# A change to a kernel

A Trainium2 kernel in Tile for eight cores. Each change is traced through the code before it is run; then its result is given, and at the end why.

## The inputs

From the reference program:

~~~python
kernel_name = 'mk_recurrent_d1_jaxref_r8_c84225'
_drawn_inputs = setup_float32
def setup_float32(seed: int=0):
    np.random.seed(seed)
    _w = jnp.asarray
    def _L0_attn_setup():
        import jax, jax.numpy as jnp
        import numpy as np
        H = 16
        EPS = 1e-12
        def _l2norm(t):
            n = jnp.sqrt(jnp.sum(t * t, axis=-1, keepdims=True))
            return t / jnp.maximum(n, EPS)
        key = jax.random.key(0)
        ks = jax.random.split(key, 7)
        B, L, D = (2, 256, 128)
        s = 0.02
        return {'x': jax.random.normal(ks[0], (B, L, D), dtype=jnp.float32), 'Wq': jax.random.normal(ks[1], (D, D), dtype=jnp.float32) * s, 'Wk': jax.random.normal(ks[2], (D, D), dtype=jnp.float32) * s, 'Wv': jax.random.normal(ks[3], (D, D), dtype=jnp.float32) * s, 'Wo': jax.random.normal(ks[4], (D, D), dtype=jnp.float32) * s, 'Wb': jax.random.normal(ks[5], (D, H), dtype=jnp.float32) * s, 'bb': jnp.zeros((H,), dtype=jnp.float32)}
    _L0_attn_in = _L0_attn_setup()
    def _L0_ffn_setup():
        import jax, jax.numpy as jnp
        import numpy as np
        B, S, D, F, E = (8, 128, 128, 512, 8)
        EPS = 1e-05
        key = jax.random.key(0)
        ks = jax.random.split(key, 4)
        s = 0.02
        return {'input_features': jax.random.normal(ks[0], (B, S, D), jnp.float32), 'centroids': jax.random.normal(ks[1], (E, D), jnp.float32) * 0.1, 'ln_g': jnp.ones((E, D), jnp.float32), 'ln_b': jnp.zeros((E, D), jnp.float32), 'w1': jax.random.normal(ks[2], (E, D, F), jnp.float32) * s, 'b1': jnp.zeros((E, F), jnp.float32), 'w2': jax.random.normal(ks[3], (E, F, D), jnp.float32) * s, 'b2': jnp.zeros((E, D), jnp.float32)}
    _L0_ffn_in = _L0_ffn_setup()
    _d = {'L0_attn_x': _L0_attn_in['x'], 'L0_attn_Wq': _L0_attn_in['Wq'], 'L0_attn_Wk': _L0_attn_in['Wk'], 'L0_attn_Wv': _L0_attn_in['Wv'], 'L0_attn_Wo': _L0_attn_in['Wo'], 'L0_attn_Wb': _L0_attn_in['Wb'], 'L0_attn_bb': _L0_attn_in['bb'], 'L0_ffn_centroids': _L0_ffn_in['centroids'], 'L0_ffn_ln_g': _L0_ffn_in['ln_g'], 'L0_ffn_ln_b': _L0_ffn_in['ln_b'], 'L0_ffn_w1': _L0_ffn_in['w1'], 'L0_ffn_b1': _L0_ffn_in['b1'], 'L0_ffn_w2': _L0_ffn_in['w2'], 'L0_ffn_b2': _L0_ffn_in['b2']}
    _x0 = _d['L0_attn_x']
    _d['L0_attn_x'] = jax.random.normal(jax.random.fold_in(jax.random.key(0), 1), (8, 512, 128), dtype=_x0.dtype)
    del _x0
    return _d
def setup_float32(seed=0):
    import zlib
    import numpy as np
    out = dict(_drawn_inputs(seed))
    spreads = {'L0_attn_bb': (0.0, 0.746),
     'L0_ffn_ln_g': (1.0, 0.6),
     'L0_ffn_ln_b': (0.0, 0.8),
     'L0_ffn_b1': (0.0, 0.8),
     'L0_ffn_b2': (0.0, 0.586)}
    factors = {'L0_attn_Wb': 5.661, 'L0_ffn_centroids': 3.4, 'L0_ffn_w1': 6.354, 'L0_ffn_w2': 4.988}
    for name, (base, spread) in spreads.items():
        noise = np.random.default_rng([zlib.crc32(name.encode()), seed]).standard_normal(out[name].shape)
        drawn = base * np.exp(spread * noise) if base else spread * noise
        out[name] = jnp.asarray(drawn.astype(out[name].dtype))
    for name, factor in factors.items():
        out[name] = (out[name] * factor).astype(out[name].dtype)
    return out
def setup_inputs():
    return {k: jnp.asarray(v).astype(jnp.bfloat16) for k, v in setup_float32(0).items()}
~~~

## The kernel

This version passes the check below.

~~~python
import numpy as np
import ml_dtypes
import concourse.bass as bass
from concourse import mybir
from concourse.replica_groups import PhysicalAddress, get_dma_mask_from_physical, logical_to_physical_core_id
F32 = mybir.dt.float32
BF = mybir.dt.bfloat16
FH = mybir.dt.float16
I32 = mybir.dt.int32
I16 = mybir.dt.int16
ALU = mybir.AluOpType
ACT = mybir.ActivationFunctionType
AX = mybir.AxisListType
EPS = 1e-5
NT = 4
NE = 8
CAP = 112
HACT = (0, 3, 4, 7)
WARM = (6, 36)
ORDER = [
    3, 0, 1, 10, 229, 223, 4, 15, 5, 16, 6, 2, 17, 11, 7, 18, 8, 12, 19, 9, 86, 57, 58, 85, 13, 59, 90, 64,
    89, 14, 60, 88, 93, 87, 75, 61, 20, 92, 65, 62, 91, 76, 63, 21, 22, 23, 97, 77, 24, 94, 66, 95, 25, 103,
    26, 70, 96, 27, 67, 28, 104, 107, 29, 68, 30, 102, 108, 113, 31, 69, 32, 33, 105, 106, 34, 35, 71, 83, 98,
    36, 109, 37, 38, 72, 39, 84, 110, 111, 114, 40, 73, 41, 99, 42, 43, 112, 44, 118, 45, 46, 47, 48, 49, 50,
    138, 119, 150, 151, 140, 120, 139, 122, 152, 74, 124, 161, 160, 78, 153, 126, 142, 157, 154, 79, 123, 162,
    125, 158, 159, 147, 127, 121, 148, 51, 52, 53, 54, 149, 55, 56, 100, 141, 173, 101, 115, 116, 155, 129,
    117, 174, 128, 156, 80, 244, 137, 245, 143, 131, 81, 233, 134, 237, 246, 230, 82, 247, 130, 224, 136, 133,
    178, 231, 144, 235, 132, 175, 135, 211, 179, 239, 168, 187, 176, 202, 212, 215, 199, 170, 213, 216, 177,
    203, 180, 225, 248, 188, 226, 200, 240, 227, 166, 241, 232, 189, 228, 236, 242, 164, 243, 181, 145, 190,
    234, 201, 191, 146, 167, 214, 238, 169, 217, 192, 171, 218, 250, 182, 249, 254, 204, 163, 165, 221, 251,
    219, 193, 183, 205, 194, 185, 252, 206, 197, 172, 253, 198, 209, 195, 207, 184, 220, 208, 196, 222, 210,
    186
]
BANKS = [
    0, 1, 3, 2, 4, 5, 7, 6, 1, 1, 7, 6, 5, 3, 0, 3, 4, 2, 1, 6, 0, 2, 3, 4, 4, 1, 5, 3, 5, 7, 7, 2, 0, 6, 2,
    6, 1, 1, 5, 3, 7, 3, 0, 2, 1
]
ASSIGN = {106: 'V', 131: 'V', 132: 'V', 136: 'V', 142: 'V', 143: 'G', 159: 'V', 160: 'G', 161: 'V', 162: 'V', 164: 'G',
          165: 'G', 168: 'G', 169: 'G', 180: 'G', 253: 'V'}
def input_shard_spec():
    return {"L0_attn_x": (("core_a", "core_b", "hbm"), None, None)}
def _consts():
    p = np.arange(128)
    bf = {}
    bf["center"] = np.eye(128) - 1.0 / 128
    bf["triu"] = p[:, None] <= p[None, :]
    bf["row01"] = np.repeat((p[:, None] < 2), 128, axis=1)
    cb = np.zeros((128, 32))
    cb[0] = np.tile(512 * (np.arange(8) - 4), 4)
    cb[1] = -1
    bf["cbase"] = cb
    bf["bones"] = p[:, None] // 8 == p[None, :] // 8
    bf["bones32"] = (p[:, None] // 8) % 4 == np.arange(32)[None, :] // 8
    bf["bones16"] = p[:, None] // 8 == np.arange(16).reshape(4, 4).T.reshape(1, 16)
    bf["causal"] = p[:, None] % 32 <= np.arange(32)[None, :]
    f32 = {}
    f32["eps"] = np.repeat(np.array([[EPS, EPS * EPS]]), 128, axis=0)
    f32["hm4"] = (p[:, None] // 8) % 4 == np.arange(4)[None, :]
    f32["sidx"] = p[:, None] + 512 * (np.arange(8)[None, :] - 4)
    return bf, f32
def _pack(nc, pool):
    bf, f32 = _consts()
    off, cols, o = {}, [], 0
    for d, dt, npdt in ((f32, F32, np.float32), (bf, BF, ml_dtypes.bfloat16)):
        for k, v in d.items():
            raw = np.ascontiguousarray(np.asarray(v, dtype=np.float32).astype(npdt)).view(np.uint16)
            off[k] = (o, raw.shape[1], dt)
            o += raw.shape[1]
            cols.append(raw)
    dram = nc.inline_tensor(np.ascontiguousarray(np.concatenate(cols, axis=1)).view(ml_dtypes.bfloat16), name="consts")
    t = pool.tile([128, o], BF, name="consts_sb")
    return dram, t, {k: (t[:, a:a + n].bitcast(F32) if dt == F32 else t[:, a:a + n]) for k, (a, n, dt) in off.items()}
class _Bank:
    count = 0
    def __init__(self, pool, dt, idx):
        self.pool, self.dt, self.idx, self.t = pool, dt, idx, None
    def __getitem__(self, key):
        if self.t is None:
            b = BANKS[self.idx]
            self.t = self.pool.tile([128, 512 if self.dt == F32 else 1024], self.dt, tag=f"b{b}", name=f"p{self.idx}", bufs=1)
        return self.t[key]
def kernel(tc, ins, outs):
    nc = tc.nc
    out = outs[0]
    V, S, G, T = nc.vector, nc.scalar, nc.gpsimd, nc.tensor
    x_d = ins["L0_attn_x"]
    ops, ALTS = [], {}
    pid = nc.sync.partition_id()
    nbank = [0]
    with tc.sbuf_pool(name="sb", bufs=1) as sb, tc.psum_pool(name="ps", bufs=1) as pp:
        def op(fn):
            ops.append(fn)
        def opx(**alts):
            alts = {k: v if isinstance(v, tuple) else (0.0, v) for k, v in alts.items()}
            ALTS[len(ops)] = {k: v[0] for k, v in alts.items()}
            ops.append(alts[ASSIGN.get(len(ops), next(iter(alts)))][1])
        def bank(dt=F32):
            nbank[0] += 1
            return _Bank(pp, dt, nbank[0] - 1)
        def tile(shape, dt, name):
            return sb.tile(shape, dt, name=name)
        def r4(ap):
            return ap.rearrange("p (i d) -> p i d", i=NT)
        op(lambda: S.preload_act_table_set("natural_log_exp_and_others"))
        ones = tile([128, 128], BF, "ones")
        op(lambda: V.memset(ones[:], 1.0))
        ident = tile([128, 128], BF, "ident")
        op(lambda: G.affine_select(out=ident[:], in_=ones[:], compare_op=ALU.is_equal, fill=0.0, base=0, pattern=[[-1, 128]], channel_multiplier=1))
        xt = tile([128, NT, 128], BF, "xt")
        op(lambda: nc.sync.dma_start(out=xt[:], in_=x_d[0, :, :].rearrange("(p i) d -> p i d", i=NT)))
        cent = tile([8, 128], BF, "cent")
        op(lambda: nc.scalar.dma_start(out=cent[:], in_=ins["L0_ffn_centroids"][:, :]))
        cdram, ctile, C = _pack(nc, sb)
        op(lambda: nc.sync.dma_start(out=ctile[:], in_=cdram[:, :]))
        W = {}
        for k, eng in (("Wq", nc.scalar), ("Wk", nc.sync), ("Wv", nc.scalar)):
            W[k] = tile([128, 128], BF, k)
            op(lambda k=k, eng=eng: eng.dma_start(out=W[k][:], in_=ins["L0_attn_" + k][:, :]))
        wb = tile([128, 16], BF, "wb")
        op(lambda: nc.sync.dma_start(out=wb[:], in_=ins["L0_attn_Wb"][:, :]))
        gb = tile([16, 128], BF, "gb")
        b1b = tile([128, 512], BF, "b1b")
        bb = tile([128, 16], BF, "bb")
        b2b = tile([128, NE, 128], BF, "b2b")
        op(lambda: V.memset(bb[:], 0.0))
        op(lambda: G.dma_start(out=gb[0:8, :], in_=ins["L0_ffn_ln_g"][:, :]))
        op(lambda: G.dma_start(out=gb[8:16, :], in_=ins["L0_ffn_ln_b"][:, :]))
        op(lambda: nc.scalar.dma_start(out=b1b[0:8, :], in_=ins["L0_ffn_b1"][:, :]))
        op(lambda: nc.sync.dma_start(out=bb[0:1, :], in_=ins["L0_attn_bb"][:].unsqueeze(0)))
        w1 = [tile([128, 4, 512], BF, f"w1_{i}") for i in range(2)]
        w2 = [tile([128, 4, 4, 128], BF, f"w2_{i}") for i in range(2)]
        srow = tile([128, 512], FH, "srow")
        sloth = tile([128, NT], FH, "sloth")
        sdram = nc.dram_tensor("slots", [512], FH, kind="Internal")
        pd = bank()
        for n, m in ((4, WARM[0]), (1, WARM[1])):
            for _ in range(m):
                op(lambda n=n: T.matmul(pd[:, 0:128 * n], ones[:], ones[:].unsqueeze(1).broadcast_to([128, n, 128]), start=True, stop=True))
        every = tile([128, 8, 512], BF, "every")
        rank = tile([128, NT, 8], I32, "rank")
        op(lambda: G.iota(rank[:], pattern=[[0, NT], [-1, 8]], base=7, channel_multiplier=0))
        iota = tile([128, 8, CAP], I16, "iota")
        op(lambda: G.iota(iota[:], pattern=[[512, 8], [1, CAP]], base=-2048, channel_multiplier=0))
        pc = bank(BF)
        op(lambda: T.transpose(pc[:, 0:8], cent[:], ident[0:8, 0:8]))
        cTb = tile([128, 8], BF, "cTb")
        op(lambda: V.tensor_copy(cTb[:], pc[:, 0:8]))
        pcc = bank()
        op(lambda: T.matmul(pcc[:, 0:8], C["center"], cTb[:], start=True, stop=True))
        cT = tile([128, 16], BF, "cT")
        op(lambda: V.tensor_copy(cT[:, 0:8], pcc[:, 0:8]))
        op(lambda: V.tensor_tensor(cT[:, 8:16], pcc[:, 0:8], cT[:, 0:8], op=ALU.subtract))
        pxt = bank(BF)
        op(lambda: [T.transpose(pxt[:, i * 128:(i + 1) * 128], xt[:, i, :], ident[:]) for i in range(NT)])
        xT = tile([128, 512], BF, "xT")
        opx(S=(.478, lambda: S.copy(xT[:], pxt[:, 0:512])), V=(.33, lambda: V.tensor_copy(xT[:], pxt[:, 0:512])))
        pa = bank()
        def f_aff():
            r = []
            for i in range(NT):
                r.append(T.matmul(pa[:, i * 8:i * 8 + 8], xT[:, i * 128:(i + 1) * 128], cT[:, 0:8], start=True, stop=False))
                r.append(T.matmul(pa[:, i * 8:i * 8 + 8], xT[:, i * 128:(i + 1) * 128], cT[:, 8:16], start=False, stop=True))
            return r
        op(f_aff)
        key = tile([128, NT, 8], F32, "key")
        op(lambda: V.scalar_tensor_tensor(key[:].bitcast(I32), pa[:, 0:32].bitcast(I32).rearrange("p (i e) -> p i e", e=8), -8, rank[:],
                                          op0=ALU.bitwise_and, op1=ALU.bitwise_or))
        amax = tile([128, NT], F32, "amax")
        op(lambda: V.reduce_max(amax[:], key[:], axis=AX.X))
        oh = tile([128, NT, 8], BF, "oh")
        op(lambda: V.tensor_tensor(oh[:], key[:], amax[:].unsqueeze(2).broadcast_to([128, NT, 8]), op=ALU.is_equal))
        ohf = oh[:].rearrange("p i e -> p (i e)")
        pcum = bank()
        op(lambda: T.matmul(pcum[:, 0:32], C["row01"], C["cbase"], start=True, stop=True, skip_group_check=True))
        def f_cum():
            r = [T.matmul(pcum[:, 0:32], C["triu"], ohf, start=False, stop=True, skip_group_check=True)]
            for k in range(1, NT):
                r.append(T.matmul(pcum[:, 8 * k:32], ones[:], ohf[:, 0:32 - 8 * k], start=False, stop=True, skip_group_check=True))
            return r
        op(f_cum)
        tmp = tile([128, NT, 8], F32, "tmp")
        op(lambda: V.tensor_tensor(tmp[:], pcum[:, 0:32].rearrange("p (i e) -> p i e", e=8), oh[:], op=ALU.mult))
        slot = tile([128, NT], F32, "slot")
        op(lambda: V.reduce_sum(slot[:], tmp[:], axis=AX.X))
        op(lambda: V.tensor_copy(sloth[:], slot[:]))
        for i in range(2):
            op(lambda i=i: nc.sync.dma_start(out=w1[i][:], in_=ins["L0_ffn_w1"][4 * i:4 * i + 4].rearrange("e d f -> d e f")))
            if i == 0:
                op(lambda: nc.sync.dma_start(out=w2[0][:], in_=ins["L0_ffn_w2"][0:4].rearrange("e (p c) d -> p e c d", c=4)))
        op(lambda: nc.sync.dma_start(out=sdram[:].rearrange("(p i) -> p i", i=NT), in_=sloth[:]))
        op(lambda: nc.sync.dma_start(out=w2[1][:], in_=ins["L0_ffn_w2"][4:8].rearrange("e (p c) d -> p e c d", c=4)))
        op(lambda: nc.sync.dma_start(out=srow[:], in_=sdram[:].unsqueeze(0).broadcast_to([128, 512])))
        op(lambda: nc.sync.dma_start(out=b2b[:].rearrange("p e d -> p (e d)"), in_=ins["L0_ffn_b2"][:, :].flatten().unsqueeze(0).broadcast_to([128, 1024])))
        W["Wo"] = tile([128, 128], BF, "Wo")
        op(lambda: nc.sync.dma_start(out=W["Wo"][:], in_=ins["L0_attn_Wo"][:, :]))
        pcnt = bank()
        op(lambda: [T.matmul(pcnt[:, 0:8], ones[:], oh[:, i, :], start=(i == 0), stop=(i == NT - 1)) for i in range(NT)])
        cnt = tile([128, 1], I32, "cnt")
        op(lambda: V.reduce_max(cnt[:], pcnt[:, 0:8], axis=AX.X))
        st = tile([128, NT, 6], F32, "st")
        mv = tile([128, NT, 2], F32, "mv")
        for i in range(NT):
            op(lambda i=i: V.bn_stats(st[:, i, :], xt[:, i, :]))
        for i in range(NT):
            op(lambda i=i: V.bn_aggr(mv[:, i, :], st[:, i, :]))
        ln0, ln1, rr = tile([128, NT], F32, "ln0"), tile([128, NT], F32, "ln1"), tile([128, NT], F32, "rr")
        for s in (slice(0, 2), slice(2, 4)):
            op(lambda s=s: S.activation(ln0[:, s], mv[:, s, 1], ACT.Ln, bias=C["eps"][:, 0:1]))
            op(lambda s=s: S.activation(rr[:, s], ln0[:, s], ACT.Exp, scale=-0.5))
        op(lambda: S.activation(ln1[:], mv[:, :, 1], ACT.Ln, bias=C["eps"][:, 1:2], scale=1.0 + EPS))
        alpha = tile([128, NT], F32, "alpha")
        ia = tile([128, NT], F32, "ia")
        op(lambda: V.tensor_tensor(alpha[:], amax[:], rr[:], op=ALU.mult))
        op(lambda: S.activation(ia[:], alpha[:], ACT.Exp, scale=-1.0))
        op(lambda: V.tensor_scalar(ia[:], ia[:], 1.0, 1e30, op0=ALU.add, op1=ALU.min))
        op(lambda: V.reciprocal(alpha[:], ia[:]))
        xn = tile([128, NT, 128], BF, "xn")
        nmr = tile([128, NT], F32, "nmr")
        op(lambda: V.scalar_tensor_tensor(nmr[:, 2:4], mv[:, 2:4, 0], -1.0, rr[:, 2:4], op0=ALU.mult, op1=ALU.mult))
        for i in range(NT):
            on_v = (.223, lambda i=i: V.tensor_scalar(xn[:, i, :], xt[:, i, :], mv[:, i, 0:1], rr[:, i:i + 1], op0=ALU.subtract, op1=ALU.mult))
            if i < 2:
                opx(V=on_v)
            else:
                opx(S=(.33, lambda i=i: S.activation(xn[:, i, :], xt[:, i, :], ACT.Identity, bias=nmr[:, i:i + 1], scale=rr[:, i:i + 1])), V=on_v)
        xnT = tile([128, 512], BF, "xnT")
        for i in range(0, NT, 2):
            pxn = bank(BF)
            for q in range(2):
                op(lambda i=i, q=q, pxn=pxn: T.transpose(pxn[:, q * 128:(q + 1) * 128], xn[:, i + q, :], ident[:]))
            def f_xnT(f, i=i, pxn=pxn):
                return f(xnT[:].rearrange("p (t i) -> p i t", i=NT)[:, i:i + 2, :], pxn[:, 0:256].rearrange("p (i t) -> p i t", i=2))
            opx(S=(.264, lambda f=f_xnT: f(S.copy)), V=(.33, lambda f=f_xnT: f(V.tensor_copy)))
        ratio = tile([128, NT], F32, "ratio")
        op(lambda: V.tensor_tensor(ratio[:], ln1[:], ln0[:], op=ALU.subtract))
        op(lambda: S.activation(ratio[:], ratio[:], ACT.Exp, scale=-0.5))
        xna = tile([128, NT, 128], BF, "xna")
        op(lambda: G.tensor_tensor(xna[:], xn[:], ia[:].unsqueeze(2).broadcast_to([128, NT, 128]), op=ALU.mult))
        pg = bank(BF)
        op(lambda: T.transpose(pg[:, 0:16], gb[:, :], ident[0:16, 0:16]))
        gbT = tile([128, 16], F32, "gbT")
        op(lambda: V.tensor_copy(gbT[:], pg[:, 0:16]))
        P = tile([128, NT, NE * CAP], BF, "P")
        for i in range(NT):
            op(lambda i=i: V.tensor_scalar(P[:, i, :], iota[:].rearrange("p e s -> p (e s)"), slot[:, i:i + 1], ratio[:, i:i + 1], op0=ALU.is_equal, op1=ALU.mult))
        xg = tile([128, NE, CAP], BF, "xg")
        pgx = [bank(), bank()]
        for i in range(NT):
            for q in range(2):
                op(lambda i=i, q=q: T.matmul(pgx[q][:, 0:4 * CAP], xn[:, i, :], P[:, i, q * 4 * CAP:(q + 1) * 4 * CAP], start=(i == 0), stop=(i == NT - 1)))
        for e in range(NE):
            def f_xg(on_act, e=e, px=pgx[e // 4]):
                src = px[:, (e % 4) * CAP:(e % 4 + 1) * CAP]
                if on_act:
                    return S.activation(xg[:, e, :], src, ACT.Identity, bias=gbT[:, 8 + e:9 + e], scale=gbT[:, e:e + 1])
                return V.tensor_scalar(xg[:, e, :], src, gbT[:, e:e + 1], gbT[:, 8 + e:9 + e], op0=ALU.mult, op1=ALU.add)
            opx(S=(.33, lambda f=f_xg: f(True)), V=(.305, lambda f=f_xg: f(False)))
        fq, fk = bank(), bank()
        qn, kn = tile([128, 512], BF, "qn"), tile([128, 512], BF, "kn")
        sqq, sqk = tile([128, 512], BF, "sqq"), tile([128, 512], BF, "sqk")
        op(lambda: T.matmul(fk[:], W["Wk"][:], xnT[:], start=True, stop=True))
        op(lambda: T.matmul(fq[:], W["Wq"][:], xnT[:], start=True, stop=True))
        opx(S=(.478, lambda: S.copy(kn[:], fk[:])), V=(.6, lambda: V.tensor_copy(kn[:], fk[:])))
        opx(S=(.478, lambda: S.copy(qn[:], fq[:])), V=(.6, lambda: V.tensor_copy(qn[:], fq[:])))
        opx(S=(.478, lambda: S.activation(sqk[:], kn[:], ACT.Square)), V=(.335, lambda: V.tensor_tensor(sqk[:], kn[:], kn[:], op=ALU.mult)),
            G=(1.1, lambda: G.tensor_tensor(sqk[:], kn[:], kn[:], op=ALU.mult)))
        opx(S=(.478, lambda: S.activation(sqq[:], qn[:], ACT.Square)), V=(.335, lambda: V.tensor_tensor(sqq[:], qn[:], qn[:], op=ALU.mult)),
            G=(1.1, lambda: G.tensor_tensor(sqq[:], qn[:], qn[:], op=ALU.mult)))
        pq2, pk2 = bank(), bank()
        rq = tile([128, 512], F32, "rq")
        op(lambda: T.matmul(pq2[:], C["bones"], sqq[:], start=True, stop=True))
        op(lambda: S.activation(rq[:], pq2[:], ACT.Ln))
        op(lambda: S.activation(rq[:], rq[:], ACT.Exp, scale=-0.5))
        op(lambda: [T.matmul(pk2[:, i * 16:(i + 1) * 16], sqk[:, i * 128:(i + 1) * 128], C["bones16"], start=True, stop=True) for i in range(NT)])
        rk = tile([128, 64], F32, "rk")
        op(lambda: S.activation(rk[:], pk2[:, 0:64], ACT.Ln))
        op(lambda: S.activation(rk[:], rk[:], ACT.Exp, scale=-0.5))
        pv, pb = bank(), bank()
        def f_beta():
            r = []
            for i in range(NT):
                r.append(T.matmul(pb[:, i * 16:(i + 1) * 16], xnT[:, i * 128:(i + 1) * 128], wb[:].rearrange("p (g j) -> p j g", j=4), start=True, stop=False))
                r.append(T.matmul(pb[:, i * 16:(i + 1) * 16], C["row01"], bb[:].rearrange("p (g j) -> p j g", j=4), start=False, stop=True))
            return r
        op(f_beta)
        op(lambda: [T.matmul(pv[:, i * 128:(i + 1) * 128], xnT[:, i * 128:(i + 1) * 128], W["Wv"][:].rearrange("p (g j d) -> p j d g", j=4, d=8), start=True, stop=True) for i in range(NT)])
        bs = tile([128, 64], F32, "bs")
        op(lambda: S.activation(bs[:], pb[:, 0:64], ACT.Exp, scale=-1.0))
        op(lambda: S.activation(bs[:], bs[:], ACT.Ln, bias=1.0))
        op(lambda: S.activation(bs[:], bs[:], ACT.Exp, scale=-1.0))
        op(lambda: V.scalar_tensor_tensor(bs[:], rk[:], 1e12, bs[:], op0=ALU.min, op1=ALU.mult))
        vt = tile([128, NT, 32, 4], BF, "vt")
        op(lambda: V.tensor_tensor(vt[:].rearrange("p i (j d) g -> p (i j) d g", d=8), pv[:].rearrange("p (a d g) -> p a d g", d=8, g=4),
                                   bs[:].rearrange("p (a g) -> p a g", g=4).unsqueeze(2).broadcast_to([128, 16, 8, 4]), op=ALU.mult))
        ptk = bank(BF)
        op(lambda: [T.transpose(ptk[:, i * 128:(i + 1) * 128], kn[:, i * 128:(i + 1) * 128], ident[:]) for i in range(NT)])
        kt = tile([128, NT, 128], BF, "kt")
        opx(S=(.478, lambda: S.copy(kt[:].rearrange("p i d -> p (i d)"), ptk[:, 0:512])), V=(.33, lambda: V.tensor_copy(kt[:].rearrange("p i d -> p (i d)"), ptk[:, 0:512])))
        kx = tile([128, 16, 4, 32], BF, "kx")
        for j in range(4):
            kxj = {k: (d, lambda j=j, eng=eng: eng.tensor_scalar(kx[:, :, j, :], kn[:].rearrange("p (c t) -> p c t", t=32), C["hm4"][:, j:j + 1], None, op0=ALU.mult))
                   for k, d, eng in (("V", .263, V), ("G", 1.55, G))}
            opx(S=(.5, lambda j=j: S.mul(kx[:, :, j, :], kn[:].rearrange("p (c t) -> p c t", t=32), C["hm4"][:, j:j + 1])), **kxj)
        PT = tile([128, NE, 512], BF, "PT")
        for e in range(NE):
            opx(**{k: (d, lambda e=e, eng=eng: eng.tensor_scalar(PT[0:CAP, e, :], srow[0:CAP, :], C["sidx"][0:CAP, e:e + 1], None, op0=ALU.is_equal))
                   for k, d, eng in (("V", .263, V), ("G", 1.534, G))})
        pf = [bank(), bank()]
        for q in range(2):
            op(lambda q=q: T.matmul(pf[q][:, 0:256], ident[:], xna[:, 2 * q:2 * q + 2, :].rearrange("p i d -> p (i d)"), start=True, stop=True, skip_group_check=True))
        def f_pf(ee, i):
            return T.matmul(pf[i // 2][:, (i % 2) * 128:(i % 2) * 128 + 128], PT[0:CAP, ee, :].rearrange("s (t i) -> s i t", i=NT)[:, i, :], o[0:CAP, ee, :], start=False, stop=True, skip_group_check=True)
        h = tile([128, NE, 4 * CAP], BF, "h")
        o = tile([128, NE, 128], BF, "o")
        po2 = None
        def f_w1(ph, e):
            r = []
            for c in range(4):
                cs = slice(c * CAP, (c + 1) * CAP)
                r.append(T.matmul(ph[:, cs], w1[e // 4][:, e % 4, :].rearrange("d (f c) -> d c f", c=4)[:, c, :], xg[:, e, :], start=True, stop=True))
            return r
        pb1 = bank(BF)
        op(lambda: [T.transpose(pb1[:, c * 8:c * 8 + 8], b1b[:].rearrange("e (f c) -> e c f", c=4)[0:8, c, :], ident[0:8, 0:8]) for c in range(4)])
        b1T = tile([128, 4, 8], F32, "b1T")
        op(lambda: V.tensor_copy(b1T[:].rearrange("p c e -> p (c e)"), pb1[:, 0:32]))
        def f_h(e, ph):
            return [S.activation(h[:, e, c * CAP:(c + 1) * CAP], ph[:, c * CAP:(c + 1) * CAP], ACT.Relu, bias=b1T[:, c, e:e + 1]) for c in range(4)]
        for e in range(NE):
            ph = bank()
            op(lambda e=e, ph=ph: f_w1(ph, e))
            if e in HACT:
                op(lambda e=e, ph=ph: f_h(e, ph))
            else:
                op(lambda e=e, ph=ph: V.tensor_tensor(h[:, e, :].rearrange("p (c s) -> p c s", c=4), ph[:, 0:4 * CAP].rearrange("p (c s) -> p c s", c=4),
                                                      b1T[:, :, e:e + 1].broadcast_to([128, 4, CAP]), op=ALU.add))
                opx(**{k: (d, lambda e=e, eng=eng: eng.tensor_scalar(h[:, e, :], h[:, e, :], 0.0, None, op0=ALU.max)) for k, d, eng in (("V", .18, V), ("G", 1.35, G))})
            if e % 2 == 0:
                po2 = bank()
            oo = (e % 2) * 128
            op(lambda e=e, po2=po2, oo=oo: [T.matmul(po2[0:CAP, oo:oo + 128], h[:, e, c * CAP:(c + 1) * CAP], w2[e // 4][:, e % 4, c, :],
                                                     start=(c == 0), stop=(c == 3)) for c in range(4)])
            if e % 2 == 1:
                def f_o(e=e, po2=po2):
                    ov = o[0:CAP, e - 1:e + 1, :].rearrange("p e d -> p (e d)")
                    return V.tensor_tensor(ov, po2[0:CAP, 0:256], b2b[0:CAP, e - 1:e + 1, :].rearrange("p e d -> p (e d)"), op=ALU.add)
                op(f_o)
                for ee in (e - 1, e):
                    for q in range(2):
                        op(lambda ee=ee, q=q: [f_pf(ee, i) for i in (2 * q, 2 * q + 1)])
        vdram = nc.dram_tensor("values", [512, 128], BF, kind="Internal")
        vx = tile([128, 16, 32, 4], BF, "vx")
        op(lambda: V.memset(vx[:], 0.0))
        op(lambda: nc.sync.dma_start(out=vdram[:, :].rearrange("(i p) f -> p i f", i=NT), in_=vt[:].rearrange("p i a g -> p i (a g)")))
        for j in range(4):
            op(lambda j=j: nc.sync.dma_start(out=vx[32 * j:32 * j + 32, :, 8 * j:8 * j + 8, :].rearrange("t c a g -> t c (a g)"), in_=vdram[:, 32 * j:32 * j + 32].rearrange("(c t) f -> t c f", t=32)))
        sf = tile([128, 8, 32], BF, "sf")
        zero = tile([128, 128], BF, "zero")
        op(lambda: V.memset(zero[:], 0.0))
        bk = bank()
        def f_st():
            r = [T.matmul(bk[:, 0:32], zero[:], zero[:, 0:32], start=True, stop=True, skip_group_check=True)]
            todo = [(128, s, i) for s in range(2, 8) for i in range(s // 2)] + [(64, s, s // 2) for s in range(1, 8, 2)]
            for n, s, i in todo:
                for g in range(4):
                    gs_ = slice(32 * g, 32 * g + 32)
                    r.append(T.matmul(bk[gs_, s * 32:(s + 1) * 32], kt[0:n, i, gs_], vt[0:n, i, :, g], start=False, stop=True,
                                      tile_position=(0, 32 * g), skip_group_check=True))
            return r
        op(f_st)
        op(lambda: V.tensor_tensor(sf[:, 1:8, :], bk[:, 32:256].rearrange("p (s d) -> p s d", d=32), C["bones32"].unsqueeze(1).broadcast_to([128, 7, 32]), op=ALU.mult))
        sm = tile([128, 4, 16, 32], BF, "sm")
        so = tile([128, 4, 8, 32], BF, "so")
        for g in range(4):
            psc, pso = bank(), bank()
            rows = slice(32 * g, 32 * g + 32)
            op(lambda g=g, rows=rows, psc=psc: [T.matmul(psc[:, c * 32:(c + 1) * 32], kx[rows, c, :, :], qn[rows, c * 32:(c + 1) * 32],
                                                         start=True, stop=True, tile_position=(32 * g, 0)) for c in range(16)])
            op(lambda g=g, rows=rows, pso=pso: [T.matmul(pso[:, b * 32:(b + 1) * 32], kx[rows, 2 * b, :, :], qn[rows, b * 64 + 32:b * 64 + 64],
                                                         start=True, stop=True, tile_position=(32 * g, 0)) for b in range(8)])
            op(lambda g=g, psc=psc: V.tensor_tensor(sm[:, g, :, :], psc[:].rearrange("p (c l) -> p c l", c=16),
                                                    C["causal"].unsqueeze(1).broadcast_to([128, 16, 32]), op=ALU.mult))
            opx(S=(.264, lambda g=g, pso=pso: S.copy(so[:, g, :, :].rearrange("p b l -> p (b l)"), pso[:, 0:256])),
                V=(.335, lambda g=g, pso=pso: V.tensor_copy(so[:, g, :, :].rearrange("p b l -> p (b l)"), pso[:, 0:256])))
        po = bank()
        def f_po():
            r = [T.matmul(po[:, 0:64], zero[:], zero[:, 0:64], start=True, stop=True, skip_group_check=True)]
            for s in range(1, 8):
                for g in range(4):
                    gs_ = slice(32 * g, 32 * g + 32)
                    r.append(T.matmul(po[gs_, s * 64:(s + 1) * 64], sf[gs_, s, :], qn[gs_, s * 64:(s + 1) * 64], start=False, stop=True,
                                      tile_position=(32 * g, 32 * g), skip_group_check=True))
            return r
        op(f_po)
        def f_av():
            r = []
            for c in range(16):
                for g in range(4):
                    r.append(T.matmul(po[32 * g:32 * g + 32, c * 32:(c + 1) * 32], vx[:, c, :, g], sm[:, g, c, :],
                                      start=False, stop=True, tile_position=(0, 32 * g), skip_group_check=True))
            return r
        op(f_av)
        def f_av2():
            r = []
            for b in range(8):
                for g in range(4):
                    r.append(T.matmul(po[32 * g:32 * g + 32, b * 64 + 32:b * 64 + 64], vx[:, 2 * b, :, g], so[:, g, b, :],
                                      start=False, stop=True, tile_position=(0, 32 * g), skip_group_check=True))
            return r
        op(f_av2)
        oT = tile([128, 512], BF, "oT")
        op(lambda: V.scalar_tensor_tensor(oT[:], rq[:], 1e12, po[:], op0=ALU.min, op1=ALU.mult))
        pS = bank()
        op(lambda: [T.matmul(pS[:, i * 128:(i + 1) * 128], oT[:].rearrange("p (t i) -> p i t", i=NT)[:, i, :], W["Wo"][:], start=True, stop=True) for i in range(NT)])
        sv = tile([128, 512], BF, "sv")
        opx(S=(.478, lambda: S.copy(sv[:], pS[:])), V=(.6, lambda: V.tensor_copy(sv[:], pS[:])))
        op(lambda: S.preload_act_table_set("silu_and_others"))
        with tc.manual_schedule():
            for k in (ORDER or range(len(ops))):
                ops[k]()
        gs = tile([128, NT, 128], BF, "gs")
        mine = tile([128, NT, 128], BF, "mine")
        def combine():
            for q in range(2):
                hs = slice(2 * q, 2 * q + 2)
                for i in range(2 * q, 2 * q + 2):
                    S.activation(gs[:, i, :], pf[i // 2][:, (i % 2) * 128:(i % 2) * 128 + 128], ACT.Silu, scale=alpha[:, i:i + 1])
                for i in range(2 * q, 2 * q + 2):
                    V.tensor_tensor(gs[:, i, :], gs[:, i, :], r4(sv[:])[:, i, :], op=ALU.mult)
                V.tensor_tensor(mine[:, hs, :], gs[:, hs, :], xt[:, hs, :], op=ALU.add)
        most = nc.values_load(cnt[0:1, 0:1], min_val=0, max_val=NT * 128)
        free = [f"b{b}" for b in range(8) if b not in [BANKS[p.idx] for p in pf]]
        sk, ik = tile([128, NT], F32, "sk"), tile([128, NE], F32, "ik")
        def spill(n, dt=F32):
            return pp.tile([128, 512 if dt == F32 else 1024], dt, tag=free[n], name=f"spill{n}", bufs=1)
        with tc.If(most > CAP) as overflow:
            for k in range(1, -(-NT * 128 // CAP)):
                G.tensor_scalar(sk[:], slot[:], -float(CAP * k), None, op0=ALU.add)
                G.tensor_scalar(ik[:], C["sidx"], float(CAP * k), None, op0=ALU.add)
                for i in range(NT):
                    G.tensor_scalar(P[:, i, :], iota[:].rearrange("p e s -> p (e s)"), sk[:, i:i + 1], ratio[:, i:i + 1], op0=ALU.is_equal, op1=ALU.mult)
                for e in range(NE):
                    G.tensor_scalar(PT[0:CAP, e, :], srow[0:CAP, :], ik[0:CAP, e:e + 1], None, op0=ALU.is_equal)
                for q in range(2):
                    px = spill(q)
                    for i in range(NT):
                        T.matmul(px[:, 0:4 * CAP], xn[:, i, :], P[:, i, q * 4 * CAP:(q + 1) * 4 * CAP], start=(i == 0), stop=(i == NT - 1))
                    for e in range(4 * q, 4 * q + 4):
                        S.activation(xg[:, e, :], px[:, (e % 4) * CAP:(e % 4 + 1) * CAP], ACT.Identity, bias=gbT[:, 8 + e:9 + e], scale=gbT[:, e:e + 1])
                for e in range(NE):
                    ph, po2 = spill(2 + e % 2), spill(4 + e % 2)
                    f_w1(ph, e)
                    f_h(e, ph)
                    for c in range(4):
                        T.matmul(po2[0:CAP, 0:128], h[:, e, c * CAP:(c + 1) * CAP], w2[e // 4][:, e % 4, c, :], start=(c == 0), stop=(c == 3))
                    S.copy(o[0:CAP, e, :], po2[0:CAP, 0:128])
                    G.tensor_tensor(o[0:CAP, e, :], o[0:CAP, e, :], b2b[0:CAP, e, :], op=ALU.add)
                    for i in range(NT):
                        f_pf(e, i)
            combine()
        with overflow.Else():
            combine()
        with tc.collective(replica_groups=[list(range(8))], shared_outs=[every[:]], sems=2) as cc_:
            for arm in tc.SwitchCoreId([mybir.EngineType.Pool], n=256):
                me = arm.logical % 8
                def phys(r):
                    return logical_to_physical_core_id((arm.logical - me + r) % 128, arm.node_id_4, trn_type="TRN2")
                dst = phys(0)
                if me:
                    pa_ = PhysicalAddress.from_phys(dst)
                    for q in range(2):
                        cc_.remote_dma(every[:, me, q * 256:(q + 1) * 256], mine[:, 2 * q:2 * q + 2, :].rearrange("p i d -> p (i d)"), remote_sem=cc_.sems[q],
                                       pid=pa_.pnc, routing_id=pa_.rid, dma_engine_mask=get_dma_mask_from_physical(phys(me), dst))
                else:
                    n = sum(bin(get_dma_mask_from_physical(phys(r), dst)).count("1") for r in range(1, 8))
                    cc_.wait_entry_barrier(synchronizes=[every[:]])
                    for q in range(2):
                        cc_.wait_inc(cc_.sems[q], n, acquire=[every[:, 1:8, q * 256:(q + 1) * 256]])
        with tc.If(pid == 0):
            for q in range(2):
                nc.sync.dma_start(out=out[0].rearrange("(p i) d -> p i d", i=NT)[:, 2 * q:2 * q + 2, :], in_=mine[:, 2 * q:2 * q + 2, :])
            for q in range(2):
                nc.sync.dma_start(out=out[1:8].rearrange("r (p i) d -> p r (i d)", i=NT)[:, :, q * 256:(q + 1) * 256], in_=every[:, 1:8, q * 256:(q + 1) * 256])
~~~

## The check

Each version is built for the chip and then run in the instruction-level simulator with its race detector on. The run must end, and the outputs must be finite and agree with the reference within bounds. A version can fail by a data race, a semaphore race, a deadlock, NaN or inf, wrong values, a read of memory that it has not written, or a refusal by the build. The simulator fills memory that was never written with NaN and refuses most reads of bytes that still belong to an earlier tile. Tile gives a tile its slot at its first write; tiles of one tag take their slots in the order in which the code first writes them, while other ready work may be reordered; a deadlock over slots is found when the kernel is built.

## Change 1, to the kernel above

~~~diff
--- before.py
+++ after.py
@@ -14,29 +14,12 @@
 EPS = 1e-5
 NT = 4
 NE = 8
-CAP = 112
+CAP = 64
 HACT = (0, 3, 4, 7)
 WARM = (6, 36)
-ORDER = [
-    3, 0, 1, 10, 229, 223, 4, 15, 5, 16, 6, 2, 17, 11, 7, 18, 8, 12, 19, 9, 86, 57, 58, 85, 13, 59, 90, 64,
-    89, 14, 60, 88, 93, 87, 75, 61, 20, 92, 65, 62, 91, 76, 63, 21, 22, 23, 97, 77, 24, 94, 66, 95, 25, 103,
-    26, 70, 96, 27, 67, 28, 104, 107, 29, 68, 30, 102, 108, 113, 31, 69, 32, 33, 105, 106, 34, 35, 71, 83, 98,
-    36, 109, 37, 38, 72, 39, 84, 110, 111, 114, 40, 73, 41, 99, 42, 43, 112, 44, 118, 45, 46, 47, 48, 49, 50,
-    138, 119, 150, 151, 140, 120, 139, 122, 152, 74, 124, 161, 160, 78, 153, 126, 142, 157, 154, 79, 123, 162,
-    125, 158, 159, 147, 127, 121, 148, 51, 52, 53, 54, 149, 55, 56, 100, 141, 173, 101, 115, 116, 155, 129,
-    117, 174, 128, 156, 80, 244, 137, 245, 143, 131, 81, 233, 134, 237, 246, 230, 82, 247, 130, 224, 136, 133,
-    178, 231, 144, 235, 132, 175, 135, 211, 179, 239, 168, 187, 176, 202, 212, 215, 199, 170, 213, 216, 177,
-    203, 180, 225, 248, 188, 226, 200, 240, 227, 166, 241, 232, 189, 228, 236, 242, 164, 243, 181, 145, 190,
-    234, 201, 191, 146, 167, 214, 238, 169, 217, 192, 171, 218, 250, 182, 249, 254, 204, 163, 165, 221, 251,
-    219, 193, 183, 205, 194, 185, 252, 206, 197, 172, 253, 198, 209, 195, 207, 184, 220, 208, 196, 222, 210,
-    186
-]
-BANKS = [
-    0, 1, 3, 2, 4, 5, 7, 6, 1, 1, 7, 6, 5, 3, 0, 3, 4, 2, 1, 6, 0, 2, 3, 4, 4, 1, 5, 3, 5, 7, 7, 2, 0, 6, 2,
-    6, 1, 1, 5, 3, 7, 3, 0, 2, 1
-]
-ASSIGN = {106: 'V', 131: 'V', 132: 'V', 136: 'V', 142: 'V', 143: 'G', 159: 'V', 160: 'G', 161: 'V', 162: 'V', 164: 'G',
-          165: 'G', 168: 'G', 169: 'G', 180: 'G', 253: 'V'}
+ASSIGN = {}
+ORDER = None
+BANKS = [0] * 400
 def input_shard_spec():
     return {"L0_attn_x": (("core_a", "core_b", "hbm"), None, None)}
 def _consts():
~~~

### Trace

1. The diff, hunk by hunk. There is one hunk with four parts.
   - `CAP = 112` becomes 64. It touches `iota`, `P`, `xg`, `h`, the rows `0:CAP` of `PT`, `o` and `po2`, the columns `4*CAP` of `pgx` and `ph`, the test `most > CAP`, and the trip count of the overflow loop.
   - `ASSIGN` becomes empty, so every `opx` takes its first alternative.
   - `ORDER` becomes None, so `ORDER or range(len(ops))` issues the ops in the order in which the code appends them.
   - `BANKS = [0] * 400`, so every `_Bank` takes tag `b0` with `bufs=1`. `free` is computed from it.

2. CAP, shapes. `iota` is [128, 8, 64] and runs from -2048 to 4*512-512+63 = 1599, which fits int16. `P` is [128, 4, 512], and `xg` is [128, 8, 64]. In `pgx`, `px[:, 0:256]` in fp32 is 1 KiB of the 2 KiB bank. `h` has 4*64 = 256 columns per expert, and `ph[:, 0:256]` fits. `po2[0:64, 0:256]` fits. All SBUF tiles that depend on CAP shrink, so no space question arises.

3. CAP, values. Does a token with slot 64 or above get lost? Slots are `512*(e-4) + position`, and 512 tokens over 8 experts average 64, so `most > 64` is nearly certain. The overflow arm then runs k = 1 to 7, since -(-512//64) = 8. Trip k=1 compares `slot - 64` with `iota` and covers positions 64..127. A middle trip, k=4, covers 256..319. The last, k=7, covers 448..511. A shifted position outside 0..63 could only meet a neighbouring expert's window if it went below by 449 or more. Position 0 at k=7 becomes 512*(e-4) - 448, while expert e-1's window is 512*(e-4)-512 to -449. The value -448 lies just outside, so there is no false match. `sidx + 64k` on the rows 0..63 is likewise disjoint. Values alone would survive this part.

4. ASSIGN. First alternatives: `xT` and `xnT` by `S.copy`, `xn` for i<2 by V and for i≥2 by S, `xg`, `kn`, `qn`, `sqk`, `sqq`, `kt`, `kx` by S, `PT` by V, the relu by V, and `so` and `sv` by S. No first alternative is G, so this part puts no GpSimd operand in PSUM. `S.mul(kx..., C["hm4"][:, j:j+1])` takes a per-partition fp32 pointer, a scale operand that the Trainium skill's ScalarE page allows as a `[128,1]` pointer. `Square`, `Identity` and `Copy` are legal functions. This part closes.

5. ORDER. Does program order read anything before its writer? `ident` is made before the `pc` transpose, and `cT` before `f_aff`. `slot` precedes `sloth`, the slot DMA and `srow`. `gbT` and `P` precede `pgx` and `xg`. `b1T` precedes `f_h`, and `o` is written by `f_o` before the `f_pf` ops of its pair. The closure name `o` is bound by the time the ops run. `vx` is zeroed before its four loads. `bs`, `rk` and `rq` precede their uses. No read comes before its write.

6. BANKS, the sequential tiles. `_Bank.__getitem__` calls `pool.tile(... tag=f"b{b}" ... bufs=1)`, so the slot of `b0` is one. The first trips: `pd` is written by 6+36 matmuls and never touched afterwards, so it can be released. `pc` is transposed into, then read by the `cTb` copy. `pcc` is written, then read twice by V. `pxt`, `pa`, `pcum` and `pcnt` each have all their accesses appended before the next bank's first write. Each of the two `pxn` tiles is transposed into twice and copied once before the other. `pg` is read by `gbT` next. Up to here one slot is enough: each first write waits for a release whose accessors all come earlier.

7. BANKS, `pgx`. Can two tiles of this tag be live in an interleaved way? The loop is `for i in range(NT): for q in range(2): op(... T.matmul(pgx[q][:, 0:4 * CAP], ... start=(i == 0), stop=(i == NT - 1)))`. In program order the first trip, i=0, q=0, first writes `pgx[0]` and takes the only `b0` slot. The second, i=0, q=1, first writes `pgx[1]`, also tag `b0`, and needs that slot. The release of `pgx[0]` depends on all its accessors: the matmuls with q=0 for i = 1, 2, 3 and the reads by `f_xg` for e = 0..3. All of these are appended after the second matmul.

8. Could other ready work break the wait? The i=1, q=0 matmul into `pgx[0]` stands behind the blocked i=0, q=1 matmul, and both are TensorE instructions issued under `tc.manual_schedule()` in the order of `range(len(ops))`. The Trainium skill's TensorE page says matmuls start and complete in program order and only LDWEIGHTS is pulled ahead. So the blocked matmul waits for a release that needs matmuls behind it on its own queue. In the starting kernel the two tiles sit at indices 9 and 10 of `BANKS` (pd 0, pc 1, pcc 2, pxt 3, pa 4, pcum 5, pcnt 6, pxn 7 and 8, pg 9, pgx 10 and 11). Indices 10 and 11 hold 7 and 6, which are different tags. The first pair named in this step was off by one; with `pg` counted, the indices are 10 and 11, and the conclusion stands.

9. The remaining places, briefly. `fk` and `fq` are both first written before either is read; the reader of `fk` is on ScalarE, so that pair alone could drain. `pf[0]` and `pf[1]` both live until `combine()`, while `ph`, `po2`, `bk`, `psc`, `pso`, `po` and `pS` all want `b0` in between, and `f_pf` writes `pf` after them: a second circular wait. `psc` and `pso`, read in order on other engines, could drain. `free` is then `b1`..`b7`, seven tags for `spill(0..5)`, so its indexing is in range.

10. Weighing. CAP, ASSIGN and ORDER close. One PSUM slot for interleaved accumulation groups does not: `pgx[1]` waits for `pgx[0]`, whose later matmuls come behind it. It depends on no timing and is met on every schedule, and slot cycles are found when the kernel is built. The forecast is a deadlock over tag `b0`, first at the `pgx` matmuls.

Verdict before the run: it deadlocks (chance of passing: 2 in 100).

### Result

The version deadlocked.

~~~text
concourse.bass_interp.DeadlockException: Deadlock detected!
Tile p11_322 (needed by I-323, InstMatmult from kernel.py::233) is waiting for a slot of tag 'b0' of pool 'ps' (bufs=1); all of that tag's slots are held by p10_320.
If the tiles on a line above must be live at the same time, raise bufs= for their tag or give some of them another tag.
Core 0, ins I-324, InstMatmult from kernel.py::233 deadlocked waiting for instruction I-323, InstMatmult from kernel.py::233 to start in instruction I-324
Core 0, ins I-325, InstMatmult from kernel.py::233 deadlocked waiting for instruction I-324, InstMatmult from kernel.py::233 to start in instruction I-325
Core 0, ins I-329, InstMatmult from kernel.py::233 deadlocked waiting for instruction I-327, InstMatmult from kernels/tile_own_6
~~~

## Trying a fix

Step 7 found this fault: `p10_320` is `pgx[0]`, holding the one `b0` slot, and `p11_322` is `pgx[1]`, needed by I-323, with I-324 queued behind it. Other interleaved tiles need separate tags too: `pf` against everything later, and each `po2` against `ph`.

~~~diff
--- before.py
+++ after.py
@@ -20,5 +20,5 @@
 ASSIGN = {}
 ORDER = None
-BANKS = [0] * 400
+BANKS = [{19: 6, 20: 7}.get(k, k % 6) for k in range(45)]
 def input_shard_spec():
     return {"L0_attn_x": (("core_a", "core_b", "hbm"), None, None)}
~~~

The code makes 45 banks. `pf`, indices 19 and 20, keeps b6 and b7 alone; every other tile reuses a tag six indices later, after its predecessor's last access in program order. For example, `po2` 23 is read before `po2` 29 is written. Eight tags fill the eight banks, and `free` keeps six for `spill(0..5)`. The remaining risk is the overflow arm, now almost surely run for seven trips, with one extra bfloat16 rounding. Chance of passing: 86 in 100.

The patched version passed the check.

The run confirms that the cycling list cures the deadlock for the check; the patched version was not run on a chip. `CAP`, `ASSIGN` and `ORDER` stay as changed, and the single tag `b0` is given up. The result does not show whether the overflow arm ran. In the forecast, "every other tile reuses a tag six indices later" is false for 13 and 14: `b1` and `b2` are next used by 25 and 26.

## Why change 1 failed

The deciding rule comes from the stated slot rules and the message: a tile takes its slot at its first write and gives it back after its last access, so two accumulator tiles whose matmuls alternate on TensorE in an order fixed by `tc.manual_schedule()` need two slots. Before the change, separate tags for `pgx[0]` and `pgx[1]` met that need. `CAP` plays no part in the cycle: the patched version keeps it at 64 and passes.

On a chip. The build stops while the instructions are being ordered, so no program exists and nothing reaches a chip.

The trace in hindsight. The forecast was right. Steps 7 and 8 decided it.

Step 8 first says "the two tiles sit at indices 9 and 10"; they are 10 and 11, as that step itself corrects.

Step 9 says "`f_pf` writes `pf` after them" of `ph`, `po2`, `bk`, `psc`, `pso`, `po` and `pS`. For `bk`, `psc`, `pso`, `po` and `pS` this holds only through the overflow arm, which calls `f_pf(e, i)`: the `f_pf` ops of the list are all appended before `bk`. After `bk` only that arm and `combine()` still touch `pf`. The circular wait over `pf` stands, already at `pf[1]`'s first write behind `pf[0]`.

Step 9 also misses a circular wait between `po2` and `ph`: `po2` is first written at an even expert, the next expert's `ph` then needs the slot, and that expert's matmuls into the same `po2` come behind it. The failing run reached neither of these waits. The patched version lacks both: entries 19 and 20 of its `BANKS` are 6 and 7, used by no other tile, and each `po2` has another tag than the `ph` written while it is live.

To carry over. When a change merges PSUM tags or cuts their slots under `tc.manual_schedule()`, find the tiles whose accumulation groups are interleaved on TensorE, here `pgx[0]` and `pgx[1]`, and check that each has its own slot until its last read.
